# A change to a kernel

A Trainium2 kernel in raw Bass for eight cores. Each change is traced through the code before it is run; then its result is given, and at the end why.

## The inputs

From the reference program:

~~~python
kernel_name = 'mk_adaln_d1_jaxref_1024_7c2897'
def setup_inputs(seed: int = 0):
    np.random.seed(seed)
    _w = jnp.asarray
    def _L0_attn_setup():
        import jax, jax.numpy as jnp
        import numpy as np
        B, L, D = (4, 4096, 1024)
        NEG_BIG = -1e+30
        def log_g(x):
            return jnp.where(x >= 0.0, jnp.log(jax.nn.relu(x) + 0.5), -jax.nn.softplus(-x))
        key = jax.random.key(seed)
        ks = jax.random.split(key, 4)
        std = np.sqrt(2.0 / D)
        x = jax.random.normal(ks[0], (B, L, D), dtype=jnp.float32)
        W_f = jax.random.normal(ks[1], (D, D), dtype=jnp.float32) * std
        W_i = jax.random.normal(ks[2], (D, D), dtype=jnp.float32) * std
        W_h = jax.random.normal(ks[3], (D, D), dtype=jnp.float32) * std
        b_f = jnp.zeros((D,), dtype=jnp.float32)
        b_i = jnp.zeros((D,), dtype=jnp.float32)
        b_h = jnp.zeros((D,), dtype=jnp.float32)
        return {'x': x, 'W_f': W_f, 'b_f': b_f, 'W_i': W_i, 'b_i': b_i, 'W_h': W_h, 'b_h': b_h}
    _L0_attn_in = _L0_attn_setup()
    def _L0_ffn_setup():
        import jax, jax.numpy as jnp
        import numpy as np
        QB = 127.0
        EPS = 1e-05
        def _ste(x, q):
            return x + jax.lax.stop_gradient(q - x)
        def bitlinear(x, W, b):
            w_scale = jnp.clip(jnp.mean(jnp.abs(W)), EPS, None)
            Wq = _ste(W, jnp.clip(jnp.round(W / w_scale), -1.0, 1.0) * w_scale)
            x_scale = jnp.clip(jnp.max(jnp.abs(x), axis=-1, keepdims=True), EPS, None)
            xq = _ste(x, jnp.clip(jnp.round(x * (QB / x_scale)), -QB - 1.0, QB) * (x_scale / QB))
            return jnp.einsum('bnd,hd->bnh', xq, Wq) + b
        key = jax.random.key(seed)
        k0, k1, k2 = jax.random.split(key, 3)
        B, N, D = (8, 4096, 1024)
        H = int(D * 4.0)
        x = jax.random.normal(k0, (B, N, D), dtype=jnp.float32)
        W1 = jax.random.normal(k1, (H, D), dtype=jnp.float32) * 0.02
        b1 = jnp.zeros((H,), dtype=jnp.float32)
        W2 = jax.random.normal(k2, (D, H), dtype=jnp.float32) * 0.02
        b2 = jnp.zeros((D,), dtype=jnp.float32)
        return {'x': x, 'W1': W1, 'b1': b1, 'W2': W2, 'b2': b2}
    _L0_ffn_in = _L0_ffn_setup()
    _L0_c = _w((lambda *s: np.random.randn(*s).astype(np.float32) * 0.05)(8, 1024))
    _L0_wmod = _w((lambda *s: np.random.randn(*s).astype(np.float32) * 0.05)(1024, 6 * 1024) * (1024 ** -0.5))
    _d = {
        "L0_attn_x": _L0_attn_in["x"],
        "L0_attn_W_f": _L0_attn_in["W_f"],
        "L0_attn_b_f": _L0_attn_in["b_f"],
        "L0_attn_W_i": _L0_attn_in["W_i"],
        "L0_attn_b_i": _L0_attn_in["b_i"],
        "L0_attn_W_h": _L0_attn_in["W_h"],
        "L0_attn_b_h": _L0_attn_in["b_h"],
        "L0_ffn_W1": _L0_ffn_in["W1"],
        "L0_ffn_b1": _L0_ffn_in["b1"],
        "L0_ffn_W2": _L0_ffn_in["W2"],
        "L0_ffn_b2": _L0_ffn_in["b2"],
        "L0_c": _L0_c,
        "L0_wmod": _L0_wmod,
    }
    _x0 = _d["L0_attn_x"]
    _d["L0_attn_x"] = jax.random.normal(jax.random.fold_in(jax.random.key(seed), 1), (8, 2048, 1024), dtype=_x0.dtype)
    del _x0
    return _d
~~~

## The kernel

This version passes the check below. Parts that the changes do not touch are left out, as marked.

~~~python
import numpy as np
import concourse.bass as bass
import concourse.mybir as mybir
from concourse.bass_utils import run_bass_kernel_spmd
F32 = mybir.dt.float32
BF16 = mybir.dt.bfloat16
F16 = mybir.dt.float16
FP8 = mybir.dt.float8e4
U16 = mybir.dt.uint16
AF = mybir.ActivationFunctionType
ALU = mybir.AluOpType
AX = mybir.AxisListType
B, L, D, HID = 8, 2048, 1024, 4096
KC = D // 128
HC = HID // 128
# ... lines 16 to 22 stand in the diff
EPS_Q = 1e-5
QB = 127.0
MAGIC = 12582912.0
class Count:
    def __init__(self):
        self.n = 0
# ... lines 29 to 38 stand in the diff
    jobs = [("mod", j) for j in range(PRE, 24)]
    n, m = 0, 24
    for half in range(1, 7):
        for c in ABS_PLAN[half]:
            if c == "m":
                jobs.append(("mod", m))
                m += 1
            else:
                jobs.append(("abs", 0, n))
                n += 1
    jobs += [("tern", 0, i) for i in range(32)]
# ... lines 50 to 73 stand in the diff
        last[s] = n
    return slots, count, prev
SLOT, SLOT_N, SLOT_PREV = slot_table()
def bank_users():
    users = [("st", 0, 0), ("st", 0, 1)]
    for q in range(4 * 2 * T):
        users += [("mix", q, gi) for gi in range(3)]
# ... lines 81 to 87 stand in the diff
        if q == 8 * 3 + 7:
            users += [("bc", 0), ("bc", 1)]
    return users
USERS = bank_users()
def ffn2_order():
    return [(2 * ph + t, 4 * half + d) for ph in range(2) for half in range(2)
            for t in range(2) for d in range(4)]
F2ORDER = ffn2_order()
def bank_pos(*user):
    return USERS.index(user)
def build_nc():
    nc = bass.Bass("TRN2", target_bir_lowering=False)
    def din(name, shape, dt=F32):
        return nc.dram_tensor(name, shape, dt, kind="ExternalInput").ap()
# ... lines 102 to 116 left out
    RG = [sb("RG%d" % i, [128, 1024], F32) for i in range(5)]
    R = sb("R", [128, 44 * 1024], BF16)
    CPF = sb("CPF", [128, 68], F32)
# ... lines 120 to 134 left out
    GB = sb("GB", [128, KC], F32)
    GBW = sb("GBW", [128, KC], F32)
    B2G = sb("B2G", [128, KC], F32)
    TMPa = sb("TMPa", [128, KC], F32)
# ... lines 139 to 144 left out
    WSV = sb("WSV", [128, 2], F32)
# ... lines 146 to 155 left out
    def kib(a, b):
        return R[:, a * 512:b * 512]
    def mw(e):
        return kib(6 * e, 6 * e + 6)
    G = [kib(48, 56).bitcast(F32), kib(56, 64).bitcast(F32)]
    S = [kib(64, 72).bitcast(F32), SX[:]]
    LT = [kib(72, 80).bitcast(F32), kib(80, 88).bitcast(F32)]
    PRM = [W1Q[:, i * 4096:(i + 1) * 4096].bitcast(F32) for i in range(5)]
    PRM += [kib(48 + 4 * i, 52 + 4 * i).bitcast(F32) for i in range(10)]
    H1 = [kib(0, 32), kib(32, 64)]
    ET = [kib(64, 68).bitcast(F32), kib(68, 72).bitcast(F32)]
    MX, AB = kib(72, 74), kib(74, 76)
    OT = [kib(76, 78).bitcast(F32), kib(78, 80).bitcast(F32)]
    W2S = [kib(80, 84).bitcast(FP8), kib(84, 88).bitcast(FP8),
           kib(64, 68).bitcast(FP8), kib(68, 72).bitcast(FP8)]
    CBG = kib(76, 80).bitcast(F32)
# ... lines 172 to 177 stand in the diff
    PS = [PSALL[:, i * NT:(i + 1) * NT] for i in range(8)]
    BFV, BIV, BHV = CPF[:, 0:8], CPF[:, 8:16], CPF[:, 16:24]
    B1V, B2V = CPF[:, 24:56], CPF[:, 56:64]
    for col, val in ((64, EPS_LN), (65, -0.5), (66, -MAGIC), (67, 0.0)):
        nc.const_aps.register(F32, val, CPF[:, col:col + 1])
    def sem(name):
        return nc.alloc_semaphore(name)
    sCN = sem("consts")
    sON = sem("ones")
    sX = [sem("x_tile%d" % t) for t in range(T)]
    sMW = [sem("mw%d" % e) for e in range(KC)]
    sRing = [sem("ring%d" % i) for i in range(RING)]
    sWs = [sem("w2q_store%d" % i) for i in range(4)]
    sWl = [sem("w2q_load%d" % i) for i in range(4)]
# ... lines 192 to 196 left out
    sMod = sem("mod_done")
# ... lines 198 to 206 left out
    sMix = sem("mix_mm")
# ... lines 208 to 218 left out
    sTq = sem("tern_sign")
# ... lines 220 to 225 left out
    sXq = sem("x_quant")
# ... lines 227 to 229 left out
    sHq = sem("h_quant")
    sF2 = sem("ffn2_mm")
    sO1 = sem("out_scale")
    sO2 = sem("out_add")
# ... lines 234 to 240 left out
    def wide(ap, n):
        return ap.rearrange("p (n c) -> p n c", n=n)
    def rep(ap, n):
        return ap.unsqueeze(1).to_broadcast([128, n, NT])
    def slot(s):
        return MODC[:, s * 8:(s + 1) * 8]
    def ring_slot(n):
        return RG[SLOT[n]]
    def ring_wait(E, n):
        E.wait_ge(sRing[SLOT[n]], 16 * SLOT_N[n])
    def item_abs(m, i):
        return job_index("keep" if m == 1 and i < KEPT else "abs", m, i)
    def item_tern(m, i):
        return job_index("keep" if m == 1 and i < KEPT else "tern", m, i)
# ... lines 255 to 261 stand in the diff
            return
        job = JOBS[p]
        if job[0] == "mod":
            E.wait_ge(sMod, job[1] + 1)
        elif job[0] in ("tern", "keep"):
            E.wait_ge(sTq, 32 * job[1] + job[2] + 1)
        else:
            wait_abs(E, job[1], job[2])
    def wait_abs(E, m, i):
        if m == 1:
            E.wait_ge(sAbA, ABS_KIND.count("a") + (i - KEPT) % 32 + 1)
        elif ABS_KIND[i] == "a":
            E.wait_ge(sAbA, ABS_KIND[:i + 1].count("a"))
        else:
# ... lines 276 to 278 left out
    def wait_bank_free(E, *user):
# ... lines 280 to 285 left out
        elif u[0] == "st" and u[2] == 0:
            E.wait_ge(sMn, u[1] + 1)
        elif u[0] == "st":
            E.wait_ge(sVr, u[1] + 1)
        elif u[0] == "abs":
            E.wait_ge(sWsc, 1)
        elif u[0] == "tp":
# ... lines 293 to 300 left out
    def sync_program(E):
        def load_item(n):
            wait_ring_free(E, n)
            E.dma_start(out=ring_slot(n), in_=job_source(n)).then_inc(sRing[SLOT[n]], 16)
        def store_out(n):
            t, d = F2ORDER[n]
            E.wait_ge(sO2, n + 1)
            E.dma_start(out=out_img[d][:, t * NT:(t + 1) * NT],
                        in_=OT[n % 2]).then_inc(sOD[n % 2], 16)
        def load_w2q(d):
            E.wait_ge(sF2, 13 + d if d < 4 else 17 + d)
            if d in (2, 3):
                E.wait_ge(sGe, 128)
            E.wait_ge(sWs[d % 4], 32)
            E.dma_start(out=W2S[d % 4], in_=w2qd[d]).then_inc(sWl[d % 4], 16)
# ... lines 316 to 332 stand in the diff
        for n in range(16, 20):
            store_out(n)
        for n in range(20, 24):
            load_w2q(n - 16)
            store_out(n)
        for n in range(24, 32):
            store_out(n)
        E.wait_ge(sOD[0], 16 * (T * KC // 2))
        E.wait_ge(sOD[1], 16 * (T * KC // 2))
    def gpsimd_program(E):
        E.dma_start(out=wide(xt(0), KC), in_=wide(xL[0], KC)).then_inc(sX[0], 16)
        E.memset(ONB[:], 1.0)
        E.memset(ONF[:], 1.0).then_inc(sON, 1)
        for e in range(3):
            E.dma_start(out=mw(e), in_=wmx[e]).then_inc(sMW[e], 16)
        E.wait_ge(sPr[11], 16)
        E.dma_start(out=mw(3), in_=wmx[3]).then_inc(sMW[3], 16)
# ... lines 350 to 352 left out
        E.dma_start(out=wide(xt(1), KC), in_=wide(xL[1], KC)).then_inc(sX[1], 16)
        for e in range(6, KC):
            E.dma_start(out=mw(e), in_=wmx[e]).then_inc(sMW[e], 16)
        ring_wait(E, job_index("mod", 20))
        E.dma_start(out=wide(xt(2), KC), in_=wide(xL[2], KC)).then_inc(sX[2], 16)
        E.wait_ge(sMix, 3 * 10)
        E.dma_start(out=wide(xt(3), KC), in_=wide(xL[3], KC)).then_inc(sX[3], 16)
        def tern_round(m, i):
            n = item_tern(m, i)
            ring_wait(E, n)
            E.wait_ge(sWsc, m + 1)
            E.tensor_scalar(ring_slot(n), ring_slot(n), WSI[:, m:m + 1], MAGIC,
                            ALU.mult, ALU.add).then_inc(sTm, 1)
        def store_w2q(d):
            E.wait_ge(sTq, 32 + 4 * (d + 1))
# ... lines 368 to 373 stand in the diff
            if d >= 1:
                store_w2q(d - 1)
        store_w2q(KC - 1)
    def tensor_program(E):
        def stats(n, src):
            slot_sq = SQ if n < 5 else HS[(n % 4) % 2]
            b0, b1 = (bank("st", n, 0), bank("st", n, 1)) if n < 5 else (PS[6], PS[7])
            if n < 5:
                wait_bank_free(E, "st", n, 0)
            for k in range(KC):
                E.matmul(b0[:, :], ONB[:], ch(src, k), start=(k == 0), stop=(k == KC - 1))
            if n < 5:
                wait_bank_free(E, "st", n, 1)
            E.wait_ge(sSq, 2 * n + 2)
# ... lines 388 to 391 left out
        def abs_sum(m):
            b = bank("abs") if m == 0 else PS[6]
            if m == 0:
                wait_bank_free(E, "abs")
# ... lines 396 to 415 left out
        def mix_group(q):
# ... lines 417 to 419 left out
            for gi in range(2 if q == 2 else 0, 3):
# ... lines 421 to 428 left out
                i.then_inc(sMix, 1)
        def mix_first():
            def part(q, gi, k):
# ... lines 432 to 436 left out
                if k == KC - 1:
                    i.then_inc(sMix, 1)
# ... lines 439 to 454 left out
        def ffn1_pair(t, p):
# ... lines 456 to 464 left out
            if t == 0:
                E.wait_ge(sTq, 2 * p + 2)
            if p == 0:
                E.wait_ge(sXq, 2 * (t + 1))
# ... lines 469 to 475 left out
        def ffn2_group(n):
# ... lines 477 to 481 left out
            if n < 16:
                E.wait_ge(sTq, 32 + 4 * (d + 1))
            else:
                E.wait_ge(sWl[d % 4], 16 * (1 + d // 4))
            for kc in range(HC):
                if d == 0 and kc % 4 == 0:
                    E.wait_ge(sHq, 8 * t + kc // 4 + 1)
                i = E.matmul(ffn2_bank(n)[:, :], W2S[d % 4][:, kc * 128:(kc + 1) * 128],
                             ch(H1[t % 2], kc), start=(kc == 0), stop=(kc == HC - 1))
            i.then_inc(sF2, 1)
        E.wait_ge(sON, 1)
        E.wait_ge(sX[0], 16)
        stats(0, xt(0))
        mix_first()
        for q in range(2, 8 * T):
            t, e = q // 8, q % 8
            mix_group(q)
# ... lines 499 to 505 stand in the diff
                abs_sum(0)
                max_transposes(0)
        scale_bcast(0)
        for p in range(NP):
            ffn1_pair(0, p)
            if p == 1:
# ... lines 512 to 522 stand in the diff
            if p == 1:
                E.wait_ge(sBv, 2)
                max_transposes(2)
            if p == 3:
                scale_bcast(2)
            if p == 11:
                E.wait_ge(sBv, 3)
                abs_sum(1)
        for n in range(16):
            ffn2_group(n)
            if n == 0:
                E.wait_ge(sWsc, 2)
                max_transposes(3)
# ... lines 536 to 545 left out
            if n == 9:
                scale_bcast(4)
            if n == 10:
                E.wait_ge(sBv, 5)
                E.wait_ge(sX2, 32)
                stats(7, xt(3))
        for p in range(NP):
            ffn1_pair(2, p)
            if p == 0:
                E.wait_ge(sMn, 8)
                E.wait_ge(sVr, 8)
                max_transposes(5)
            if p == 2:
# ... lines 559 to 568 stand in the diff
            if n == 16:
                E.wait_ge(sBv, 7)
                max_transposes(7)
            if n == 17:
                scale_bcast(7)
    def scalar_program(E):
        ca = Count()
        E.dma_start(out=CPF[:], in_=cpack).then_inc(sCN, 16)
        E.dma_start(out=IDF[:], in_=idn).then_inc(sCN, 16)
        E.wait_ge(sCN, 48)
        E.activation(CBC, CBC, AF.Silu).then_inc(sSil, 1)
        def squares(n, half, src):
            slot_sq = SQ if n < 5 else HS[(n % 4) % 2]
            if 1 <= n < 5:
                E.wait_ge(sSt, n)
            E.activation(ch(slot_sq, 4 * half, 4), src, AF.Square).then_inc(sSq, 1)
        def mean(n):
            E.wait_ge(sSt, n + 1)
            if n >= 1:
                E.wait_ge(sNa, n)
            b = bank("st", n, 0) if n < 5 else PS[6]
            E.activation(MB[:], b[:, :], AF.Identity, scale=1.0 / D)
            E.activation(MSQ[:], b[:, :], AF.Square, scale=1.0 / D).then_inc(sMn, 1)
        def rstd(n):
            E.wait_ge(sVr, n + 1)
            E.activation(MSQ[:], MSQ[:], AF.Ln, bias=EPS_LN).then_inc(sA, ca.up())
            E.wait_ge(sA, ca.n)
            E.activation(RB[:], MSQ[:], AF.Exp, scale=-0.5).then_inc(sRs, 1)
        def evac(q):
# ... lines 598 to 600 left out
            E.wait_ge(sMix, 3 * q + 1)
            E.activation(ch(S[h % 2], i), bank("mix", q, 0)[:, :], AF.Softplus, scale=-1.0,
                         bias=NBF[:, e:e + 1]).then_inc(sEvA, 1)
            E.wait_ge(sMix, 3 * q + 2)
# ... lines 605 to 608 left out
            E.wait_ge(sMix, 3 * q + 3)
# ... lines 610 to 615 left out
        def abs_item(m, i):
            n = item_abs(m, i)
            ring_wait(E, n)
            keep = JOBS[n][0] == "keep"
            if keep and i >= 2:
                wait_abs(E, 1, i - 2)
            E.activation(AJ[i % 2] if keep else ring_slot(n), ring_slot(n), AF.Abs,
                         accum_out=ABS[m][:, i:i + 1]).then_inc(sAbA, 1)
        def tern_sign(m, i):
            n = item_tern(m, i)
            E.wait_ge(sTm, 32 * m + i + 1)
            if m == 0:
                if i == 20:
                    E.wait_ge(sCb, 1)
                dst = W1Q[:, i * 1024:(i + 1) * 1024]
            else:
                d = i // 4
                dst = W2S[d % 4][:, (i % 4) * 1024:(i % 4 + 1) * 1024]
                if i % 4 == 0:
                    E.wait_ge(sX2, 32)
                    wait_abs(E, 1, KEPT - 1)
                    if d >= 2:
                        E.wait_ge(sGe, 64)
                    if d >= 4:
                        E.wait_ge(sF2, d + 1)
                        E.wait_ge(sWs[d % 4], 16)
            E.activation(dst, ring_slot(n), AF.Sign, bias=-MAGIC,
                         saturate=False).then_inc(sTq, 1)
# ... lines 644 to 670 left out
        mean(0)
        rstd(0)
        n_abs = 0
        n_tern = 0
        for h in range(2 * T):
            t, s = h // 2, h % 2
            for i in range(4):
                evac(4 * h + i)
                if h == 1 and i == 0:
                    gate_sig(0)
                    E.wait_ge(sX[1], 16)
                    squares(1, 0, xt(1, 0, 4))
                    squares(1, 1, xt(1, 4, 4))
                if t in (1, 2) and s == 0 and i in (0, 2):
                    if i == 0:
                        E.wait_ge(sX[t + 1], 16)
                    squares(t + 1, i // 2, xt(t + 1, 2 * i, 4))
                if h == 5 and i in (0, 2):
# ... lines 689 to 696 stand in the diff
                        rstd(1)
                    if t in (1, 2) and s == 1:
# ... lines 699 to 704 stand in the diff
                    if h in ABS_MID:
                        n_abs = abs_sums(n_abs, ABS_MID[h])
# ... lines 707 to 734 stand in the diff
            if p < 10:
                if p == 6:
                    E.wait_ge(sX2, 32)
                abs_item(1, (KEPT + 12 + 2 * p) % 32)
                abs_item(1, (KEPT + 13 + 2 * p) % 32)
            if p == 3:
                scale_evac(2, BS2[0], B127[:])
# ... lines 742 to 753 stand in the diff
        rstd(6)
        for n in range(16, 32):
            tern_sign(1, n)
        scale_evac(4, BS1[0], B127X)
        E.wait_ge(sTq, 64)
        E.wait_ge(sX2, 32)
        squares(7, 0, xt(3, 0, 4))
        squares(7, 1, xt(3, 4, 4))
        mean(7)
        rstd(7)
        for p in range(NP):
            gelu_pair(2, p)
            if p == 2:
# ... lines 767 to 773 stand in the diff
        q_ = Count()
        def small(i):
            i.then_inc(sV, q_.up())
        def settle():
            E.wait_ge(sV, q_.n)
        E.wait_ge(sCN, 48)
        small(E.tensor_scalar(NBF[:], BFV, -1.0, None, ALU.mult))
        small(E.tensor_scalar(NBI[:], BIV, -1.0, None, ALU.mult))
        small(E.tensor_scalar(BHP[:], BHV, 0.5, None, ALU.add))
        small(E.tensor_copy(IDB[:], IDF[:]))
        def mod_col(j):
            if j < 2 * KC and MOD_ORDER.index(j) < PRE:
                E.wait_ge(sPr[MOD_ORDER.index(j)], 16)
                w = PRM[MOD_ORDER.index(j)]
            else:
                ring_wait(E, job_index("mod", j))
                w = ring_slot(job_index("mod", j))
            c = CBG if j >= 40 else CBC
            E.scalar_tensor_tensor(w[:], w[:], 1.0, c, ALU.mult, ALU.mult,
                                   accum_out=MODC[:, j:j + 1]).then_inc(sMod, 1)
        def var(n):
            E.wait_ge(sMn, n + 1)
            b = bank("st", n, 1) if n < 5 else PS[7]
            E.scalar_tensor_tensor(MSQ[:], b[:, :], 1.0 / D, MSQ[:], ALU.mult,
                                   ALU.subtract).then_inc(sVr, 1)
        def norm_sub(n, half, src):
            buf = HS[(n % 4) % 2]
            E.wait_ge(sRs, n + 1)
            small(E.tensor_tensor(wide(ch(buf, 4 * half, 4), 4), wide(src, 4), rep(MB, 4),
                                  ALU.subtract))
        def norm_mul(n, half, last):
            buf = HS[(n % 4) % 2]
            settle()
            i = E.tensor_tensor(wide(ch(buf, 4 * half, 4), 4), wide(ch(buf, 4 * half, 4), 4),
                                rep(RB, 4), ALU.mult)
            if last:
                i.then_inc(sNa, 1)
            else:
                small(i)
        def affine(n, k, mul, add, done):
# ... lines 814 to 827 stand in the diff
            E.tensor_tensor(S[h % 2], S[h % 2], LT[h % 2], ALU.subtract).then_inc(sD, 1)
        def gate_v(h):
            g = G[h % 2]
            E.wait_ge(sTh, h + 1)
            small(E.tensor_tensor(g, g, LT[h % 2], ALU.max))
            settle()
            small(E.scalar_tensor_tensor(g, S[h % 2], 1.0, g, ALU.subtract, ALU.mult))
        def gate_scan(h):
            t, e = h // 2, 4 * (h % 2)
            settle()
            for i in range(4):
                g = ch(G[h % 2], i)
                init = 0.0 if t == 0 else KL[:, e + i:e + i + 1]
                c = E.tensor_tensor_scan(g, ch(S[h % 2], i), g, init, ALU.mult, ALU.add)
                if i < 3:
                    small(c)
            c.then_inc(sSc, 1)
            if t < 3:
                E.wait_ge(sSc, h + 1)
                small(E.tensor_copy(KL[:, e:e + 4], wide(G[h % 2], 4)[:, :, NT - 1]))
        def gate_x2(h):
# ... lines 849 to 852 left out
            settle()
            for i in range(4):
                x = xt(t, e + i)
                E.scalar_tensor_tensor(x, ch(G[h % 2], i), GAN[:, e + i:e + i + 1], x, ALU.mult,
                                       ALU.add).then_inc(sX2, 1)
        def abs_item(i):
            n = item_abs(0, i)
            ring_wait(E, n)
            E.tensor_reduce(ABS[0][:, i:i + 1], ring_slot(n), AX.X, ALU.add,
                            apply_absolute_value=True).then_inc(sAbD, 1)
        def abs_total(m):
# ... lines 864 to 866 left out
            else:
                wait_abs(E, m, KEPT - 1)
            E.tensor_reduce(ASUM[:, m:m + 1], ABS[m][:], AX.X, ALU.add).then_inc(sAsum, 1)
        def w_scale(m):
            E.wait_ge(sAmm, m + 1)
            b = bank("abs") if m == 0 else PS[6]
            small(E.tensor_scalar(WSV[:, m:m + 1], b[:, 0:1], 1.0 / (HID * D), EPS_Q,
                                  ALU.mult, ALU.max))
            settle()
            E.reciprocal(WSI[:, m:m + 1], WSV[:, m:m + 1]).then_inc(sWsc, 1)
        mc_ = Count()
        def combine(c, mx):
            settle()
# ... lines 880 to 883 left out
        def scales(c, m):
            E.wait_ge(sTp, c + 1)
            if c >= 1:
                E.wait_ge(sBc, c)
            b = bank("tp") if c == 0 else PS[6]
            small(E.tensor_reduce(STM[:], wide(b, 4), AX.X, ALU.max))
            settle()
            small(E.tensor_scalar(STM[:], STM[:], EPS_Q, None, ALU.max))
            settle()
            small(E.reciprocal(STR[:], STM[:]))
            settle()
            small(E.tensor_scalar(VB[:], STR[:], QB, None, ALU.mult))
            settle()
            small(E.reciprocal(STR[:], VB[:]))
            small(E.tensor_tensor(wide(DGB, 4), IDB[:].unsqueeze(1).to_broadcast([128, 4, 128]),
                                  VB[:].unsqueeze(2).to_broadcast([128, 4, 128]), ALU.mult))
            settle()
            if m == 0:
                small(E.tensor_scalar(STR[:], STR[:], WSV[:, 0:1], None, ALU.mult))
                settle()
            E.tensor_tensor(wide(DGF[c], 4), IDF[:].unsqueeze(1).to_broadcast([128, 4, 128]),
                            STR[:].unsqueeze(2).to_broadcast([128, 4, 128]),
                            ALU.mult).then_inc(sDg, 1)
        def quant(buf, k, b127, done):
            c = wide(ch(buf, k, 4), 4)
            c16 = wide(ch(buf, k, 4).bitcast(F16), 4)
            small(E.tensor_tensor(c16, c, rep(b127, 4), ALU.mult))
            settle()
            E.tensor_scalar(c, c16, MAGIC, -MAGIC, ALU.add, ALU.add).then_inc(done, 1)
        def h2_norm(n, half):
            t = n - 4
            norm_sub(n, half, xt(t, 4 * half, 4))
            norm_mul(n, half, half == 1)
            if half == 0:
                settle()
            else:
                E.wait_ge(sNa, n + 1)
            for k in range(4 * half, 4 * half + 4):
                affine(n, k, CB1, slot(3), sH2)
        def magnitude(dst, src):
            small(E.tensor_scalar(dst.bitcast(U16), src.bitcast(U16), 0x7FFF, None,
                                  ALU.bitwise_and))
        def h2_max(n):
# ... lines 927 to 930 left out
            settle()
            magnitude(LMX[:], ch(buf, 0, 2))
            for k in (2, 4, 6):
                settle()
                magnitude(tmp, ch(buf, k, 2))
                settle()
                small(E.tensor_tensor(LMX[:], LMX[:], tmp, ALU.max))
        def x_quant(t, c):
            E.wait_ge(sBv, c + 1)
            quant(HS[t % 2], 0, B127X, sXq)
            quant(HS[t % 2], 4, B127X, sXq)
        def ffn1_evac(t, p):
# ... lines 943 to 945 left out
                E.wait_ge(sGe, 2 * (g - 1))
            if g in (32, 33):
                E.wait_ge(sF2, 16)
                E.wait_ge(sWs[g % 2 + 2], 32)
            E.tensor_tensor(wide(ET[g % 2], 2), wide(PSALL[:, 1024 * (g % 3):1024 * (g % 3) + 1024], 2),
                            rep(BS1[t % 2], 2), ALU.mult).then_inc(sE1, 1)
        def h_mag(t, p):
            E.wait_ge(sGe, 2 * (NP * t + p + 1))
            settle()
            if p == 0:
                E.wait_ge(sMc, mc_.n)
            magnitude(MX if p == 0 else AB, ch(H1[t % 2], 2 * p, 2))
        def h_max(t, p):
# ... lines 959 to 964 stand in the diff
            ffn1_evac(t, p)
            if p >= 2:
                h_max(t, p - 2)
        def ffn1_rest(t):
            for p in (NP - 2, NP - 1):
                h_mag(t, p)
                h_max(t, p)
        def h_quant(t, c, k):
            if k == 0:
                E.wait_ge(sBv, c + 1)
            quant(H1[t % 2], 4 * k, B127, sHq)
        def out_evac(n):
            t, d = F2ORDER[n]
# ... lines 978 to 981 left out
            E.scalar_tensor_tensor(o, ffn2_bank(n)[:, :], GBW[:, d:d + 1], BS2[t % 2][:],
                                   ALU.mult, ALU.mult).then_inc(sO1, 1)
            E.wait_ge(sO1, n + 1)
            E.scalar_tensor_tensor(o, xt(t, d), B2G[:, d:d + 1], o, ALU.add,
                                   ALU.add).then_inc(sO2, 1)
        def plan(h, lo, hi):
            d = sum(ABS_PLAN[k].count("a") + ABS_PLAN[k].count("d") for k in range(1, h))
            m = 24 + sum(ABS_PLAN[k].count("m") for k in range(1, h))
            for n, c in enumerate(ABS_PLAN[h]):
                if c == "m":
                    if lo <= n < hi:
                        mod_col(m)
                    m += 1
                else:
                    if c == "d" and lo <= n < hi:
                        abs_item(d)
                    d += 1
        def ln1_norm(n):
            for half in range(2):
                norm_sub(n, half, xt(n, 4 * half, 4))
                norm_mul(n, half, half == 1)
                if half == 0:
                    settle()
                else:
                    E.wait_ge(sNa, n + 1)
                for k in range(4 * half, 4 * half + 4):
                    affine(n, k, CA1, slot(0), sHh)
        def h0_chunk(k):
            E.wait_ge(sMod, 2 * k + 2)
            small(E.tensor_scalar(CA1[:, k:k + 1], slot(1)[:, k:k + 1], 1.0, None, ALU.add))
# ... lines 1012 to 1028 stand in the diff
        for h in range(1, 2 * T):
            t, s = h // 2, h % 2
            gate_sub(h - 1)
            if h == 1:
                gate_v(0)
                gate_scan(0)
                var(1)
                for j in range(16, 18):
                    mod_col(j)
                ln1_norm(1)
                for j in range(18, 24):
                    mod_col(j)
                E.wait_ge(sMod, 24)
                sign_floor(GAN, slot(2), -1.0)
                E.tensor_tensor(GAN[:], GAN[:], TMPa[:], ALU.mult).then_inc(sGa, 1)
                gate_x2(0)
            elif h < 6:
                if s == 1:
                    var(t + 1)
# ... lines 1048 to 1060 stand in the diff
                    settle()
            elif h == 6:
                var(4)
                plan(6, 0, 2)
                h2_norm(4, 0)
                h2_norm(4, 1)
                gate_v(5)
                gate_scan(5)
                gate_x2(5)
                h2_max(4)
                combine(0, LMX)
                abs_total(0)
# ... lines 1073 to 1107 stand in the diff
        for p in range(NP):
# ... lines 1109 to 1116 stand in the diff
                w_scale(1)
        ffn1_rest(1)
# ... lines 1119 to 1139 stand in the diff
                h2_norm(6, n - 4)
            if n == 6:
                h2_max(6)
                combine(4, LMX)
            if n == 8:
                scales(4, 0)
            if n == 10:
                x_quant(2, 4)
            if n == 11:
                var(7)
            if n in (12, 13):
                h2_norm(7, n - 12)
            if n == 14:
                h2_max(7)
                combine(5, LMX)
        for p in range(NP):
            ffn1_step(2, p)
            if p == 1:
                scales(5, 0)
            if p == 4:
                x_quant(3, 5)
        ffn1_rest(2)
# ... lines 1162 to 1171 stand in the diff
            if n == 17:
                scales(7, 1)
            if 18 <= n < 21:
                for k in range(3 * n - 54, min(3 * n - 51, 8)):
                    h_quant(3, 7, k)
            out_evac(n)
    with nc.Block() as block:
        block.sync(sync_program)
        block.vector(vector_program)
        block.scalar(scalar_program)
        block.tensor(tensor_program)
        block.gpsimd(gpsimd_program)
    return nc
_NC_CACHE = None
# ... lines 1186 to 1238 left out
~~~

## The check

Each version is built for the chip and then run in the instruction-level simulator with its race detector on. The run must end, and the outputs must be finite and agree with the reference within bounds. A version can fail by a data race, a semaphore race, a deadlock, NaN or inf, wrong values, a read of memory that it has not written, or a refusal by the build. The simulator fills memory that was never written with NaN and refuses most reads of bytes that still belong to an earlier tile. The race detector takes semaphore waits and drains, with what follows from them, as order. Queue order serves between TensorE's matmuls and transposes, except in the row-tile case below; on another engine it does not order a compute instruction's write after an earlier compute instruction's read, whatever the distance. It also counts as data races, when nothing orders them, two engines on one PSUM bank and 32-partition quadrant, reads included; two matmuls from different row tiles of one tiling mode into one bank and quadrant; and two Pool instructions in which different Q7 cores both read or both write the same 16 partitions, the cores being counted from each operand's start partition. A wait on an engine's compute instruction covers its earlier compute instructions. Most reads of SBUF or PSUM bytes last written under another tensor's name are refused, padding included.

## Change 1, to the kernel above

~~~diff
--- before.py
+++ after.py
@@ -16,7 +16,7 @@
 NT = 512
 T = L // NT
 NP = HC // 2
-RING = 14
+RING = 22
 PRE = 15
 KEPT = 7
 EPS_LN = 1e-5
@@ -29,10 +29,10 @@
     def up(self):
         self.n += 1
         return 1
-ABS_PLAN = {1: "aaa", 2: "dmmaaaammmm", 3: "maaamaaaa", 4: "dmmaaaammmm", 5: "maaamaaa",
+ABS_PLAN = {1: "aaa", 2: "ddmmaammmm", 3: "maaamaaaaa", 4: "ddmmaammmm", 5: "maaamaaaa",
             6: "ddaaaa"}
-ABS_MID = {2: 4, 3: 3, 4: 4, 5: 3, 6: 4}
-ABS_END = {1: 3, 3: 4, 5: 3}
+ABS_MID = {2: 2, 3: 3, 4: 2, 5: 3, 6: 4}
+ABS_END = {1: 3, 3: 5, 5: 4}
 ABS_KIND = "".join(c for h in range(1, 7) for c in ABS_PLAN[h] if c != "m")
 MOD_ORDER = [j for k in range(KC) for j in (k, KC + k)]
 def stream_jobs():
@@ -50,24 +50,29 @@
     jobs += [("abs", 1, i) for i in range(KEPT, 32)]
     jobs += [("keep", 1, i) for i in range(KEPT)]
     jobs += [("tern", 1, 7)] + [("mod", 40 + i) for i in range(4)]
-    jobs += [("tern", 1, 8 + i) for i in range(4)]
+    jobs += [("tern", 1, 8 + i) for i in range(8)]
     jobs += [("mod", 44 + i) for i in range(4)]
-    jobs += [("tern", 1, i) for i in range(12, 32)]
+    jobs += [("tern", 1, i) for i in range(16, 32)]
     return jobs
 JOBS = stream_jobs()
 def job_index(kind, *args):
     return JOBS.index((kind,) + args)
 def slot_table():
-    t1, t2, t3 = job_index("tern", 0, 0), job_index("keep", 1, 0), job_index("tern", 1, 10)
+    t1, ta = job_index("tern", 0, 0), job_index("abs", 1, KEPT)
+    t2, t3 = job_index("keep", 1, 0), job_index("tern", 1, 10)
+    w1 = (0, 1, 2, 3, 4, 18, 19, 20, 21)
     slots, count, prev, last = [], [], [], {}
     for n in range(len(JOBS)):
         if n < t1:
             s = n % 10
+        elif n < ta:
+            i = n - t1
+            s = i if i < 5 else i + 9 if i < 13 else w1[(i - 13) % 9]
         elif n < t2:
-            s = (n - t1) % 5
+            s = (n - ta + 1) % 5
         else:
             i = (n - t2) % KEPT
-            s = (i + t2 - t1) % 5 if i < 5 else i + 5 if n < t3 else i + 7
+            s = (i + t2 - ta + 1) % 5 if i < 5 else i + 5 if n < t3 else i + 7
         slots.append(s)
         count.append(slots.count(s))
         prev.append(last.get(s))
@@ -81,7 +86,7 @@
         t, e = q // 8, q % 8
         if e == (5 if t == 0 else 4) and t < 3:
             users += [("st", t + 1, 0), ("st", t + 1, 1)]
-        if q == 8 * 2 + 7:
+        if q == 8 * 3:
             users += [("st", 4, 0), ("st", 4, 1)]
         if q == 8 * 3 + 6:
             users += [("abs",), ("tp",)]
@@ -172,6 +177,7 @@
     B127X = LMX[:, 0:NT]
     RG += [W1Q[:, i * 4096:(i + 1) * 4096].bitcast(F32) for i in range(5)]
     RG += [HS[i][:, j:j + 2048].bitcast(F32) for i in range(2) for j in (0, 2048)]
+    RG += [kib(a, a + 4).bitcast(F32) for a in (12, 16, 20, 24, 32, 36, 40, 44)]
     AJ = [kib(80, 84).bitcast(F32), kib(84, 88).bitcast(F32)]
     DGF = [SQ[:, 2 * NT:4 * NT].bitcast(F32)] + [SX[:, 3 * NT:4 * NT]] * 7
     PSALL = nc.alloc_psum_tensor("PS", [128, 8 * NT], F32).ap()
@@ -255,7 +261,9 @@
     def wait_ring_free(E, n):
         p = SLOT_PREV[n]
         if p is None:
-            if SLOT[n] >= 10:
+            if SLOT[n] >= 14:
+                E.wait_ge(sMix, 87 if SLOT[n] < 18 else 96)
+            elif SLOT[n] >= 10:
                 E.wait_ge(sF1, NP if SLOT[n] < 12 else 2 * NP)
             elif SLOT[n] >= 5:
                 E.wait_ge(sMod, PRE)
@@ -316,17 +324,17 @@
         E.dma_start(out=CBC, in_=cB).then_inc(sCN, 16)
         for j in range(PRE):
             E.dma_start(out=PRM[j], in_=wmodC[MOD_ORDER[j]]).then_inc(sPr[j], 16)
-        for n in range(item_tern(1, 22)):
+        for n in range(item_tern(1, 19)):
             if JOBS[n] == ("mod", 16):
                 E.wait_ge(sMW[7], 16)
             load_item(n)
-        for n in range(4):
-            store_out(n)
-        for i in range(22, 32):
+        stored = 0
+        for i in range(19, 32):
+            if i in (19, 20, 23, 25, 27, 29):
+                store_out(stored)
+                stored += 1
             load_item(item_tern(1, i))
-            if i in (25, 29):
-                store_out(4 + i // 29)
-        for n in range(6, 16):
+        for n in range(stored, 16):
             store_out(n)
         for d in range(4):
             load_w2q(d)
@@ -368,6 +376,8 @@
             E.dma_start(out=w2qd[d], in_=W2S[d % 4]).then_inc(sWs[d % 4], 16)
         for i in range(32):
             tern_round(0, i)
+            if i == 1:
+                E.wait_ge(sXq, 2)
         for d in range(KC):
             for i in range(4):
                 tern_round(1, 4 * d + i)
@@ -499,7 +509,7 @@
             if e == (5 if t == 0 else 4) and t < 3:
                 E.wait_ge(sX[t + 1], 16)
                 stats(t + 1, xt(t + 1))
-            if q == 23:
+            if q == 24:
                 E.wait_ge(sX2, 8)
                 stats(4, xt(0))
             if q == 30:
@@ -512,11 +522,11 @@
                 E.wait_ge(sBv, 1)
                 E.wait_ge(sX2, 16)
                 stats(5, xt(1))
-            if p == 9:
+            if p == 7:
                 E.wait_ge(sMn, 6)
                 E.wait_ge(sVr, 6)
                 max_transposes(1)
-            if p == 12:
+            if p == 10:
                 scale_bcast(1)
         for p in range(NP):
             ffn1_pair(1, p)
@@ -559,10 +569,10 @@
                 scale_bcast(5)
         for p in range(NP):
             ffn1_pair(3, p)
-            if p == 3:
+            if p == 1:
                 E.wait_ge(sBv, 6)
                 max_transposes(6)
-            if p == 6:
+            if p == 3:
                 scale_bcast(6)
         for n in range(16, 32):
             ffn2_group(n)
@@ -689,8 +699,6 @@
                     if i == 0:
                         E.wait_ge(sX2, 8)
                     squares(4, i // 2, xt(0, 2 * i, 4))
-                if h == 6 and i == 0:
-                    mean(4)
                 if i == 1 and h < 7:
                     if h == 1:
                         mean(1)
@@ -699,6 +707,7 @@
                         mean(t + 1)
                         rstd(t + 1)
                     if h == 6:
+                        mean(4)
                         rstd(4)
                     if h >= 2:
                         gate_sig(h - 1)
@@ -707,28 +716,29 @@
                 if i == 3 and h in ABS_END:
                     n_abs = abs_sums(n_abs, ABS_END[h])
         scale_evac(0, BS1[0], B127X)
+        tern_sign(0, 0)
+        tern_sign(0, 1)
         gate_sig(6)
-        for n in range(8):
-            tern_sign(0, n)
+        tern_sign(0, 2)
+        tern_sign(0, 3)
         E.wait_ge(sX2, 16)
         squares(5, 0, xt(1, 0, 4))
         squares(5, 1, xt(1, 4, 4))
+        tern_sign(0, 4)
+        tern_sign(0, 5)
         gate_sig(7)
-        for n in range(8, 12):
+        mean(5)
+        for n in range(6, 9):
             tern_sign(0, n)
+        rstd(5)
         for p in range(NP):
             gelu_pair(0, p)
-            if p < 10:
-                tern_sign(0, 12 + 2 * p)
-                tern_sign(0, 13 + 2 * p)
-            else:
+            for n in range(9 + 3 * p, min(12 + 3 * p, 32)):
+                tern_sign(0, n)
+            if p >= 10:
                 abs_item(1, KEPT + 2 * (p - 10))
                 abs_item(1, KEPT + 2 * (p - 10) + 1)
-            if p == 1:
-                mean(5)
-            if p == 2:
-                rstd(5)
-            if p == 11:
+            if p == 10:
                 scale_evac(1, BS1[1], B127X)
         for p in range(NP):
             gelu_pair(1, p)
@@ -742,12 +752,13 @@
             if p >= 13:
                 tern_sign(1, 2 * (p - 13))
                 tern_sign(1, 2 * (p - 13) + 1)
-        for n in range(6, 12):
+        for n in range(6, 10):
             tern_sign(1, n)
         scale_evac(3, BS2[1], B127[:])
-        for n in range(12, 16):
+        for n in range(10, 16):
             tern_sign(1, n)
         E.wait_ge(sX2, 24)
+        E.wait_ge(sTq, 42)
         squares(6, 0, xt(2, 0, 4))
         squares(6, 1, xt(2, 4, 4))
         mean(6)
@@ -767,7 +778,7 @@
                 scale_evac(5, BS1[1], B127X)
         for p in range(NP):
             gelu_pair(3, p)
-            if p == 5:
+            if p == 3:
                 scale_evac(6, BS2[0], B127[:])
         scale_evac(7, BS2[1], B127[:])
     def vector_program(E):
@@ -814,14 +825,23 @@
             c = ch(HS[(n % 4) % 2], k)
             E.tensor_scalar(c, c, mul[:, k:k + 1], add[:, k:k + 1], ALU.mult,
                             ALU.add).then_inc(done, 1)
-        def sign_floor(dst, src, extra):
-            small(E.tensor_scalar(dst[:], src, 0.0, 2.0, ALU.is_ge, ALU.mult))
-            small(E.tensor_scalar(TMPa[:], src, -1.0, None, ALU.mult))
-            settle()
-            small(E.tensor_scalar(dst[:], dst[:], -1.0, extra, ALU.add, ALU.mult))
-            small(E.tensor_tensor(TMPa[:], TMPa[:], src, ALU.max))
-            settle()
-            small(E.tensor_scalar(TMPa[:], TMPa[:], 0.25, None, ALU.max))
+        def sign_floor(dst, src, extra, lo=0, hi=KC):
+            v, x, m = dst[:, lo:hi], src[:, lo:hi], TMPa[:, lo:hi]
+            small(E.tensor_scalar(v, x, 0.0, 2.0, ALU.is_ge, ALU.mult))
+            small(E.tensor_scalar(m, x, -1.0, None, ALU.mult))
+            settle()
+            small(E.tensor_scalar(v, v, -1.0, extra, ALU.add, ALU.mult))
+            small(E.tensor_tensor(m, m, x, ALU.max))
+            settle()
+            small(E.tensor_scalar(m, m, 0.25, None, ALU.max))
+            settle()
+        def gb_columns(lo, hi):
+            E.wait_ge(sMod, 40 + hi)
+            sign_floor(GB, slot(5), 1.0, lo, hi)
+            small(E.tensor_tensor(GB[:, lo:hi], GB[:, lo:hi], TMPa[:, lo:hi], ALU.mult))
+            settle()
+            small(E.tensor_tensor(B2G[:, lo:hi], GB[:, lo:hi], B2V[:, lo:hi], ALU.mult))
+            small(E.tensor_scalar(GBW[:, lo:hi], GB[:, lo:hi], WSV[:, 1:2], None, ALU.mult))
             settle()
         def gate_sub(h):
             E.wait_ge(sEvA, 12 * (h + 1))
@@ -959,6 +979,11 @@
             if p >= 1:
                 settle()
                 small(E.tensor_tensor(MX, MX, AB, ALU.max))
+        def ffn1_quant(t, c, p):
+            when = (5, 6, 7, 9, 10, 11, 15, 15)
+            for k in range(8):
+                if when[k] == p:
+                    h_quant(t, c, k)
         def ffn1_step(t, p):
             if p >= 2:
                 h_mag(t, p - 2)
@@ -1012,17 +1037,15 @@
             settle()
             affine(0, k, CA1, slot(0), sHh)
         E.wait_ge(sSil, 1)
-        for n in range(4):
+        for n in range(2):
             mod_col(MOD_ORDER[n])
         var(0)
-        for n in range(4, 6):
-            mod_col(MOD_ORDER[n])
         for half in range(2):
             norm_sub(0, half, xt(0, 4 * half, 4))
             norm_mul(0, half, half == 1)
         E.wait_ge(sNa, 1)
         for k in range(KC):
-            if k >= 3:
+            if k >= 1:
                 mod_col(k)
                 mod_col(KC + k)
             h0_chunk(k)
@@ -1048,13 +1071,13 @@
                     plan(h, 0, 1)
                     ln1_norm(t + 1)
                 else:
-                    plan(h, 0, 3)
+                    plan(h, 0, 4)
                 gate_v(h - 1)
                 if s == 0:
-                    plan(h, 3, 9)
+                    plan(h, 4, 8)
                 gate_scan(h - 1)
                 gate_x2(h - 1)
-                plan(h, 1 if s == 1 else 9, 99)
+                plan(h, 1 if s == 1 else 8, 99)
                 if h == 5:
                     E.wait_ge(sMod, 40)
                     small(E.tensor_scalar(CB1[:], slot(4), 1.0, None, ALU.add))
@@ -1073,35 +1096,32 @@
             else:
                 w_scale(0)
                 scales(0, 0)
+                gate_sub(7)
                 x_quant(0, 0)
                 gate_v(6)
                 E.tensor_copy(CBG, CBC).then_inc(sCb, 1)
-                gate_sub(7)
         gate_scan(6)
         E.wait_ge(sSc, 7)
         settle()
+        var(5)
         for p in range(NP):
             ffn1_step(0, p)
-            if p == 2:
-                var(5)
-            if p == 3:
-                h2_norm(5, 0)
-            if p == 4:
-                h2_norm(5, 1)
+            if p == 1:
+                gate_v(7)
+            if p in (3, 4):
+                h2_norm(5, p - 3)
             if p == 5:
                 h2_max(5)
                 combine(1, LMX)
             if p == 6:
-                gate_v(7)
-            if p == 7:
                 gate_scan(7)
             if p == 8:
+                scales(1, 0)
+            if p == 9:
                 gate_x2(6)
-            if p == 9:
-                scales(1, 0)
             if p == 10:
                 gate_x2(7)
-            if p == 12:
+            if p == 11:
                 x_quant(1, 1)
         ffn1_rest(0)
         combine(2, MX)
@@ -1109,8 +1129,7 @@
             ffn1_step(1, p)
             if p == 2:
                 scales(2, 1)
-            if p in (5, 6, 7, 9, 10, 11, 13, 14):
-                h_quant(0, 2, (5, 6, 7, 9, 10, 11, 13, 14).index(p))
+            ffn1_quant(0, 2, p)
             if p == 10:
                 abs_total(1)
             if p == 12:
@@ -1119,21 +1138,19 @@
         combine(3, MX)
         for j in range(40, 44):
             mod_col(j)
+        gb_columns(0, 4)
         scales(3, 1)
-        for j in range(44, 48):
-            mod_col(j)
-        E.wait_ge(sMod, 48)
-        sign_floor(GB, slot(5), 1.0)
-        small(E.tensor_tensor(GB[:], GB[:], TMPa[:], ALU.mult))
-        settle()
-        small(E.tensor_tensor(B2G[:], GB[:], B2V, ALU.mult))
-        small(E.tensor_scalar(GBW[:], GB[:], WSV[:, 1:2], None, ALU.mult))
-        settle()
         for n in range(16):
-            if n < 4:
-                h_quant(1, 3, 2 * n)
-                h_quant(1, 3, 2 * n + 1)
+            if n < 3:
+                for k in range(3 * n, min(3 * n + 3, 8)):
+                    h_quant(1, 3, k)
+            if n == 3:
+                mod_col(44)
+                mod_col(45)
             if n == 4:
+                mod_col(46)
+                mod_col(47)
+                gb_columns(4, 8)
                 var(6)
             out_evac(n)
             if n in (4, 5):
@@ -1162,10 +1179,9 @@
         combine(6, MX)
         for p in range(NP):
             ffn1_step(3, p)
-            if p == 3:
+            if p == 2:
                 scales(6, 1)
-            if 7 <= p < 15:
-                h_quant(2, 6, p - 7)
+            ffn1_quant(2, 6, p)
         ffn1_rest(3)
         combine(7, MX)
         for n in range(16, 32):
~~~

### Trace

1. Hunks in order.
- RING 14→22: `sRing` gets 22 semaphores.
- ABS_PLAN/MID/END: split of W1 abs items over engines, and the positions of mod jobs 24..39.
- stream_jobs: ("mod",44..47) move from after tern 11 to after tern 15.
- slot_table: tern(0,i) jobs get slots 0-4, 14-21, then `w1` cycling.
- bank_users: st 4 moves from q=23 to q=24.
- RG gains eight kib pieces.
- wait_ring_free: first-use waits for slots ≥14 on sMix 87/96.
- sync: load/store interleave.
- gpsimd: a wait on sXq≥2 after tern_round i=1.
- tensor: stats(4) at q==24; max_transposes and scale_bcast positions.
- scalar: mean(4), tern_sign spread, mean(5)/rstd(5) early, new sTq 42 wait.
- vector: sign_floor by columns, gb_columns, order in LN1, gate, h_quant, mod_col.

2. ABS counts. Half 1 "aaa" has 3 abs. Half 2 "ddmmaammmm" has 2 d, 2 a, 6 m. Half 3 "maaamaaaaa" has 8 a, 2 m. Half 4 is 4 abs, 6 m. Half 5 "maaamaaaa" has 7 a, 2 m. Half 6 has 2 d, 4 a. Abs total 3+4+8+4+7+6=32; m total 16, so mod 24..39. ScalarE a: 3+2+8+2+7+4=26; MID 2+3+2+3+4=14 and END 3+5+4=12 sum to 26. The counts agree.

3. Vector plan for even h: `plan(h,0,4)`, `plan(h,4,8)`, `plan(h,8,99)` cover 0..9 once. For odd h: (0,1) then (1,99). h=6: `plan(6,0,2)` covers both d. Nothing is skipped.

4. Ring slots for tern(0,i), t1 being the start. i<5 gives 0-4; i=5..12 gives 14..21; i=13..31 gives w1[(i-13)%9]: 13→0, 14→1, …, 17→4, 18→18, 19→19, 20→20, 21→21, 22→0, …, 26→4, 27→18, …, 30→21, 31→0. From ta: `(n-ta+1)%5`, so abs(1,7) takes slot 1, then 2,3,4,0. Abs 25 items: the first keep has n-ta=25. Keep i<5: (i+26)%5 = 1,2,3,4,0; i=5,6 give 10,11. Before t3: i+5 is 10, 11; after: 12, 13. First-use waits for 10..13 are unchanged in code, `elif SLOT[n] >= 10` after the ≥14 test.

5. Slots 14..21 are kib 12-16,16-20,20-24,24-28 (14-17) and 32-36,36-40,40-44,44-48 (18-21). `mw(e)` is kib(6e,6e+6): 12..28 is mw 2,3 and part of 4 (24-30). 32-48 covers mw5 (30-36), mw6, mw7. Mix is group q with e=q%8. sMix≥87 = 3·29: q=0..28 done; q=28 has e=4, the last user of mw4 in t=3. 96 = all. So the last matmul reads are covered: mw2,3,4 by q≤28. mix_first writes q 0,1 and part of q=2; the total is 3 per group, with q==2's gi 0,1 moved to mix_first, so 96 in all. sMix increments are all TensorE's, in order.

6. H1[0]=kib(0,32), H1[1]=kib(32,64). Does gelu(0,p) write H1[0] over slots 14-17 (kib 12-28) while W1 items sit there? H1[0] chunk pair p: each ch is 512 bf16 = 1 KiB, so pair p covers kib 2p..2p+2. Slot 14 at kib 12-16 is pairs 6,7; 15 is 8,9; 16 is 10,11; 17 is pairs 12,13. Slots 14-17 are used by tern i=5..8 only. Scalar signs 6..8 before the loop: `for n in range(6, 9)`; 5 earlier. Signs 5-8 read before gelu_pair(0,6) on the same ScalarE. A write after a read on one non-Tensor engine is not ordered by queue; is there a wait? gelu(0,p) waits on sE1, from vector ffn1_evac, after sF1, after ffn1_pair (0,p) `wait_ge(sTq, 2*p+2)`: p=6 needs sTq≥14, which covers tern_sign 0..13, so signs 5..8 are complete. Ordered transitively. The Pool rewrite in place is covered by sTm then sign.

7. H1[1] = kib 32-64 is written by gelu in t=1: slots 18-21 at 32-48. Last users are tern(0,27..30). gelu_pair(1,0) writes kib 32 after sF1 of pair (1,0), which follows all t=0 pairs; p=15 waits sTq≥32. Covered. But do gelu pairs in t=0 touch anything else? They write only H1[0]. Also G = kib 48-64, untouched by the slots.

8. kib 12-48 before first use: RG slot names alias R, one tensor, so no foreign name. Writers before were mw loads; DMA overwrites whole 4 KiB per partition: kib(a,a+4) is 2048 bf16 = 1024 F32. Matches [128,1024]. PRM 5..14 use kib 48-88, no overlap.

9. DMA into slot 0 for i=13: previous is tern i=0, wait sTq≥1. Slot 18 for i=18: prev i=9, sTq≥10. i=31 slot 0: prev i=22, sTq≥23. abs(1,7) slot 1: prev is i=23, sTq≥24. Fine. Queue progress: in-order sync loader reaches i=5, blocked on sMix 87; i=9 on 96. Does anything before depend on later loads? Mixing needs mods up to 39 and abs; those are earlier in JOBS. No cycle. First 5 terns wait previous users of slots 0-4, of the n%10 stream: mod or abs jobs, served by earlier halves.

10. SQ/slots 5-9: the old terns used none of slots 5-9, and the new ones use none as well. W1Q written by tern_sign from i=0: `dst=W1Q[:, i*1024:...]`; RG slots 5-9 lie in W1Q as fp32: 4096 fp8 bytes each. Sign i=0..19 overwrites slots 5-9, which hold abs/mod jobs. All abs(0,*) are complete before sWsc 1 (abs_total), which tern_round waits for; mods ≤39 by vector `sMod` order: w_scale comes after `E.wait_ge(sMod, 40)` at h=5. Then W1Q i≥20: `if i == 20: E.wait_ge(sCb, 1)` since W1Q 20480+ holds CBC, copied to CBG = kib 76-80. sCb is now raised after `x_quant(0,0)` and gate_v(6). CBG overlaps LT[0]= kib 72-80. gate_v(6) uses LT[0] `tensor_tensor(g, g, LT[h % 2], max)`. Its first op is settled before its second op; the copy writes after the settle. In gate_v, `small(...)`, `settle()`, so the max's read is complete. gate_sub(6), reading LT[0], is earlier, in an h=7 iteration; settles cover it.

11. gate_sub(7) moved before x_quant: it reads S[1], LT[1], waits `sEvA 96`. Formerly it was after the copy. Its sD feeds gate_sig(7) on ScalarE, which comes later. S[1]=SX. DGF[1..7] = `SX[:, 3*NT:4*NT]`: scales(1) writes DGF[1] at p==8; SX is read by gate_scan(7) at p==6. gate_scan's completions: last `c.then_inc(sSc,1)`; `t<3` is false for h=7, so the wait is elsewhere: gate_x2(7) has left-out head lines. scales(1,0) at p=8 writes DGF[1] while the scan of i=3 in gate_scan(7) reads ch(S[1],3) = SX[:,3NT:4NT].12. The closure: ffn1_step(0,7) issues `small` magnitudes after the scan and settles on them; a wait on a later instruction covers earlier ones. The DGF write comes after those waits.

13. Does mean(5) before the gelu loop deadlock? It waits sSt≥6, i.e. stats(5) after ffn1_pair(0,1): sTq≥4 (signs 0-3 issued earlier), sXq≥2, sBv≥1, sX2≥16, squares(5) issued. No gelu is needed. Pool's new `E.wait_ge(sXq, 2)` stops only rounds 2 on; ScalarE needs rounds 0 and 1 before gate_sig(6), and x_quant(0,0) precedes gate_v(6). rstd(5) needs var(5), now before the vector loop. gate_sig(7) needs gate_sub(7), already issued. No cycle.

14. FFN1 t=0 supply: before gelu_pair(0,p) signs 0..8+3p exist, against the need 2p+2: p=0 9≥2, p=7 30≥16; 31 is issued at p=7. Max_transposes(1) after pair 7 needs combine(1) at vector p=5; scales(1,0) at p=8; scale_bcast(1) after pair 10; scale_evac(1) after gelu 10; x_quant at p=11. Consistent.

15. stats(4) after mix_group(24): `users` appends it after mix q=24, matching. mean(4) after evac(25) on ScalarE; evac(25) needs mix 25, which follows stats(4), which needs squares(4) from h=5. The later banks of st 4 (mix 27) wait sMn≥5, before evac(27). Closes. The stream loads in step with step 3: a36 needs slot of m26, done at the end of vector h=3.

16. W2 slots, index n-t2: tern7 0, mods40-43 1-4, tern8,9 slots 10,11, tern10..14 slots 0-4, tern15 12, mod44 13, mod45-47 0-2, tern16,17 3,4, tern18 12, tern19 13, tern20-22 0-2. HS[0] (slots 10,11) last serves tern 9; squares(6) overwrites it after `E.wait_ge(sTq, 42)`, 32+10. HS[1] keeps sTq 64. Both reads are ordered.

17. Store/load loop. Up to tern 18 the loads need sTq≤48 only, reachable without stores. i=19: store 0, then load waits sMod 45; vector reaches mod_col(44) at n=3 after out_evac(2), which needs store 0: issued. i=20: store 1, so out_evac(3) proceeds; tern21, 22 need mod 46, 47 at n=4. i=23: store 2 before out_evac(4). Load 23 needs tern16's sign: sF2≥5, after var(6). i=25 store 3, 27 store 4, 29 store 5; `stored`=6 matches the remaining range. Load 31 needs tern24: sF2≥7, group 6. It closes.

18. Is scale_evac(3), now after 10 signs instead of 12, safe? TensorE groups n=0,1 need sTq 36, 40; n=2 needs 44. A scale_bcast(3) placed after n=2 would close a cycle with signs 10, 11. That line is in 536-545, left out; the sibling `if n == 17: scale_bcast(7)` after max_transposes at 16 follows an n=1 pattern, yet the printed lines do not settle it.

19. gb_columns(0,4) waits sMod 44, (4,8) 48; columns 4-7 first serve out_evac(8), after n=4. TMPa and GB slices are separated by `settle`. WSV column 1 exists since w_scale(1). GAN's caller uses full columns.

20. ffn1_quant covers k 0..7, with 6 and 7 both at p=15; scales(2)/(6) at p=2, bcast and evac at p=3, first h_quant at p=5. For t=3 max_transposes(6) after pair 1 waits sBv≥6, and combine(6) is already issued. h0 chunks: j=0, 8 first, then k and 8+k, matching sMod 2k+2.

21. Weighing: no failure follows from printed lines. The open risk is step 18's unseen bcast position, a possible deadlock. The riskiest new access is the ring DMA into mw space later overwritten by H1, closed by `E.wait_ge(sMix, 87 if SLOT[n] < 18 else 96)` and `E.wait_ge(sTq, 2 * p + 2)`. The forecast is that it will pass.

Verdict before the run: it passes the check (chance of passing: 77 in 100).

### Result

The version failed with a data race.

~~~text
RaceCondition: Single-core race (core 0)
READ(R) without proper synchronization with prior op WRITE(R) which is DVE instruction #444, but this READ is only synchronized with DVE instructions through #443.
Prior Instruction I-1334 : DVE TensorScalarPtr out=[dt.float32@R_set+19456:[[22528, 128], [1, 512]]] in=[dt.bfloat16@X_set+1024:[[16384, 128], [1, 512]], dt.float32@B2G_set+2:[[8, 128], [1, 1]], dt.float32@R_set+19456:[[22528, 128], [1, 512]]] op0=AluOpType.add reverse0=False op1=AluOpType.add reverse1=False apply_transpose=False is_tensor_scalar_addr=False is_scalar_tensor_tensor=True is_tensor_tensor_scan=False negate_second_output=False  update:S[out_add]++1
Current Instruction I-1336 : DVE TensorScalarPtr out=[dt.float32@HS1_set+1024:[[2048, 128], [1, 1024]], dt.float32@MODC_set+44:[[48, 128], [1, 1]]] in=[dt.float32@HS1_set+1024:[[2048, 128], [1, 1024]], 1, dt.float32@R_set+19456:[[22528, 128], [1, 1024]]] op0=AluOpType.mult reverse0=False op1=AluOpType.mult reverse1=False apply_transpose=False is_tensor_scalar_addr=False is_scalar_tensor_tensor=True is_tensor_tensor_scan=False negate_second_output=False  update:S[mod_done]++1
~~~

## Trying a fix

The READ is `mod_col(44)`: it writes `MODC_set+44` and takes 1024 floats from `R_set+19456`, byte 77824 or kib 76, which is `CBG`. The prior WRITE has 512 floats there and reads `B2G_set+2`: it is the second instruction of `out_evac(2)` into `OT[0]`, kib 76 to 78. `OT[1]` is kib 78 to 80, so `out_evac(0)` and `out_evac(1)` already destroy all of `CBG`. The change moved columns 44 and 45 to `n == 3`, and 46 and 47 to `n == 4`; a wait would only order reads of wrong data. A repair has to finish all four reads before `out_evac(0)`. Those of columns 45 to 47 must also follow `scales(3, 1)`: their ring loads need signs 10 to 12, which follow `scale_evac(3)`. The spot after the first `h_quant` calls supplies both.

~~~diff
--- before.py
+++ after.py
@@ -1145,11 +1145,9 @@
                 for k in range(3 * n, min(3 * n + 3, 8)):
                     h_quant(1, 3, k)
-            if n == 3:
-                mod_col(44)
-                mod_col(45)
+            if n == 0:
+                for j in range(44, 48):
+                    mod_col(j)
+                gb_columns(4, 8)
             if n == 4:
-                mod_col(46)
-                mod_col(47)
-                gb_columns(4, 8)
                 var(6)
             out_evac(n)
~~~

`gb_columns(4, 8)` waits for `sMod` 48, so every read of `CBG` ends before `OT` is written. `h_quant(1, 3, 0)` already waited for `scale_evac(3)` before `out_evac(0)`, and the run got past it, so step 18's risk is gone. Signs 10 to 12 then need no output, and the loads through tern 18 need no store. The new risk is a stall at `n == 0`, or a later fault that this one hid. Chance of passing: 86 in 100.

The patched version passed the check.

The run confirms that all reads of `CBG` now end before `out_evac(0)`, without a stall; the patched version was not run on a chip. The patch cures the fault. It gives up spreading columns 44 to 47 over `n == 3` and `n == 4`, beside the outputs, but keeps them behind the first `h_quant` calls. Moving `gb_columns(4, 8)` along with them was not tested alone. The same lines placed directly after `scales(3, 1)`, ahead of the output loop, would also meet both conditions; that was not tried.

## Why change 1 failed

The VectorE page of the Trainium skill warns of what is behind the message: its automatic DRAIN does not make a same-engine read after a write safe; for the check, two such VectorE instructions need a wait or an explicit drain. The rule behind the lost values is that a shared buffer must be dead before its bytes are reused. Before change 1, all eight late `mod_col` calls and `E.wait_ge(sMod, 48)` stood ahead of the output loop, which protected both the data and the order.

A chip would be harmed too: `mod_col` would multiply the modulation weights by output data in place of the copy of `CBC`.

The trace in hindsight. Step 17 wrote the failing order itself: "vector reaches mod_col(44) at n=3 after out_evac(2)". It followed only slots and semaphores and never asked what `mod_col` reads besides its ring slot. Step 10 named "CBG = kib 76-80" but compared it with LT[0] alone, at the earlier copy; the OT line stands in the same printed list. Step 19 checked sMod, TMPa, GB and WSV for the new columns, not `c = CBG if j >= 40 else CBC`.

Step 10 also stated where CBC lies in W1Q, though its definition is not printed. Step 16 gave the remainder `i` as the slot wherever `i` is below 5: by `(i + t2 - ta + 1) % 5`, as in step 4, the slots are 1, 2, 3, 4, 0, so tern 7 has slot 1 and mods 45 to 47 have slots 1 to 3. Apart from tern 15 and mod 44, the first users of slots 12 and 13, each of these jobs still follows the one seven places earlier, so the orders drawn from it stand. Step 17's "sTq≤48 only" left out that the loads of tern 11 to 14 follow mods 40 to 43 and wait on sMod, and that the first uses of slots 12 and 13 wait on sF1; neither needs a store. Step 18's possible deadlock did not occur: the failing run had already passed the `sBv` wait in `h_quant(1, 3, 0)`, and the patched version completed.

To carry over. When a computation is moved later past a phase boundary, list every operand it reads, shared constants included, and check each address range against the buffers the later phase writes under other names.
